# Rebalancing the slots of the image pipeline: patch-matmul split, low-half L operands, low-half V, the residual copy and the routing tail

A Trainium2 kernel in raw Bass, reviewed for correctness before it was run.

## The reference

~~~python
import numpy as np
import jax
import jax.numpy as jnp
def _softmax(x, axis=-1):
    return jax.nn.softmax(x, axis=axis)
def _gelu(x):
    return jax.nn.gelu(x, approximate=True)
def _silu(x):
    return jax.nn.silu(x)
def _sigmoid(x):
    return jax.nn.sigmoid(x)
def _layernorm(x, axis=-1, eps=1e-05):
    m = jnp.mean(x, axis=axis, keepdims=True)
    v = jnp.var(x, axis=axis, keepdims=True)
    return (x - m) / jnp.sqrt(v + eps)
def _scatter_add(tgt, idx, src, axis=0):
    return tgt.at[idx].add(src)
def _segment_sum(src, seg, n):
    return jax.ops.segment_sum(src, seg, n)
kernel_name = 'mk_vit_tower_d1_tok_img768_r4_93bbf6'
def setup_inputs(seed: int=0):
    np.random.seed(seed)
    _w = jnp.asarray
    def _rec_inputs():
        import jax
        import jax.numpy as jnp
        _rk = jax.random.key(seed)
        x = -0.00016672 + 0.999947 * jax.random.normal(jax.random.fold_in(_rk, 1), (64, 3, 224, 224), jnp.float32)
        return x
    x = _rec_inputs()
    def _L0_tok_setup():
        import jax, jax.numpy as jnp
        import numpy as np
        PATCH = 16
        def _patchify(x, p):
            B, C, H, W = x.shape
            Hp, Wp = (H // p, W // p)
            xu = x.reshape(B, C, Hp, p, Wp, p).transpose(0, 1, 2, 4, 3, 5)
            num_patches = Hp * Wp
            return xu.reshape(B, num_patches, -1)
        key = jax.random.key(seed)
        k1, k2, k3 = jax.random.split(key, 3)
        B, C, H = (64, 3, 96)
        hidden = 192
        d = C * PATCH * PATCH
        x = jax.random.normal(k1, (B, C, H, H), dtype=jnp.float32)
        W = jax.random.normal(k2, (hidden, d), dtype=jnp.float32) * 0.02
        b = jax.random.normal(k3, (hidden,), dtype=jnp.float32) * 0.02
        return {'x': x, 'W': W, 'b': b}
    _L0_tok_all = _L0_tok_setup()
    _L0_tok_in = {k: v for k, v in _L0_tok_all.items() if k in ('W', 'b')}
    del _L0_tok_all
    def _L0_attn_setup():
        import jax, jax.numpy as jnp
        import numpy as np
        import math
        B, S, E = (2, 512, 192)
        H = 12
        V = 50257
        EPS = 1e-05
        def _layernorm(x, w):
            mu = jnp.mean(x, axis=-1, keepdims=True)
            var = jnp.mean(jnp.square(x - mu), axis=-1, keepdims=True)
            return (x - mu) * jax.lax.rsqrt(var + EPS) * w
        key = jax.random.key(seed)
        ks = jax.random.split(key, 7)
        x = jax.random.normal(ks[0], (B, S, E), dtype=jnp.float32)
        e = jax.random.normal(ks[1], (B, S, E), dtype=jnp.float32)
        p = jax.random.normal(ks[2], (B, S, E), dtype=jnp.float32)
        ln_w = jnp.ones((E,), dtype=jnp.float32)
        W_qk = 0.02 * jax.random.normal(ks[3], (H, E), dtype=jnp.float32)
        W_o = 0.02 / math.sqrt(2 * 12) * jax.random.normal(ks[4], (E, H * E), dtype=jnp.float32)
        wte = 0.02 * jax.random.normal(ks[5], (V, E), dtype=jnp.float32)
        return {'x': x, 'e': e, 'p': p, 'ln_w': ln_w, 'W_qk': W_qk, 'W_o': W_o, 'wte': wte}
    _L0_attn_all = _L0_attn_setup()
    _L0_attn_in = {k: v for k, v in _L0_attn_all.items() if k in ('e', 'p', 'ln_w', 'W_qk', 'W_o', 'wte')}
    del _L0_attn_all
    def _L0_ffn_setup():
        import jax, jax.numpy as jnp
        import numpy as np
        import math
        B, S, D = (4, 1024, 192)
        E = 8
        TOP_K = 2
        H = 512
        CAP_F = 1.25
        EPS = 1e-06
        ALPHA = 1.0
        key = jax.random.key(seed)
        k0, k1, k2, k3 = jax.random.split(key, 4)
        x = jax.random.normal(k0, (B, S, D), jnp.float32)
        gate_w = jax.random.normal(k1, (E, D), jnp.float32) * 0.02
        w13 = jax.random.normal(k2, (E, 2 * H, D), jnp.float32) * 0.02
        w2 = jax.random.normal(k3, (E, D, H), jnp.float32) * 0.02
        norm_w = jnp.ones((E, D), jnp.float32)
        return {'x': x, 'gate_w': gate_w, 'w13': w13, 'w2': w2, 'norm_w': norm_w}
    _L0_ffn_all = _L0_ffn_setup()
    _L0_ffn_in = {k: v for k, v in _L0_ffn_all.items() if k in ('gate_w', 'w13', 'w2', 'norm_w')}
    del _L0_ffn_all
    return {'x': x, 'L0_tok_W': _L0_tok_in['W'], 'L0_tok_b': _L0_tok_in['b'], 'L0_attn_e': _L0_attn_in['e'], 'L0_attn_p': _L0_attn_in['p'], 'L0_attn_ln_w': _L0_attn_in['ln_w'], 'L0_attn_W_qk': _L0_attn_in['W_qk'], 'L0_attn_W_o': _L0_attn_in['W_o'], 'L0_attn_wte': _L0_attn_in['wte'], 'L0_ffn_gate_w': _L0_ffn_in['gate_w'], 'L0_ffn_w13': _L0_ffn_in['w13'], 'L0_ffn_w2': _L0_ffn_in['w2'], 'L0_ffn_norm_w': _L0_ffn_in['norm_w']}
def reference(x, L0_tok_W, L0_tok_b, L0_attn_e, L0_attn_p, L0_attn_ln_w, L0_attn_W_qk, L0_attn_W_o, L0_attn_wte, L0_ffn_gate_w, L0_ffn_w13, L0_ffn_w2, L0_ffn_norm_w):
    import jax
    import jax.numpy as jnp
    def _L0_tok_ref(x, W, b):
        import jax, jax.numpy as jnp
        import numpy as np
        PATCH = 16
        def _patchify(x, p):
            B, C, H, W = x.shape
            Hp, Wp = (H // p, W // p)
            xu = x.reshape(B, C, Hp, p, Wp, p).transpose(0, 1, 2, 4, 3, 5)
            num_patches = Hp * Wp
            return xu.reshape(B, num_patches, -1)
        patches = _patchify(x, PATCH)
        return jnp.einsum('bnd,hd->bnh', patches, W) + b
    def _L0_attn_ref(x, e, p, ln_w, W_qk, W_o, wte):
        import jax, jax.numpy as jnp
        import numpy as np
        import math
        B, S, E = (2, 512, 192)
        H = 12
        V = 50257
        EPS = 1e-05
        def _layernorm(x, w):
            mu = jnp.mean(x, axis=-1, keepdims=True)
            var = jnp.mean(jnp.square(x - mu), axis=-1, keepdims=True)
            return (x - mu) * jax.lax.rsqrt(var + EPS) * w
        xb, sb, eb = x.shape
        xn = _layernorm(x, ln_w)
        avg_wte = jnp.mean(wte, axis=0)
        Q = xn[:, None, :, :] * W_qk[None, :, None, :]
        attn = jnp.einsum('bhse,bhte->bhst', Q, Q) / math.sqrt(eb)
        causal = jnp.tril(jnp.ones((sb, sb), dtype=bool))
        attn = jnp.where(causal[None, None], attn, -jnp.inf)
        attn = jax.nn.softmax(attn, axis=-1)
        Vv = xn[:, None, :, :] - avg_wte[None, None, None, :]
        out = jnp.einsum('bhst,bhte->bhse', attn, Vv)
        N_reg = 1.0 / jnp.arange(1, sb + 1, dtype=jnp.float32)
        out = out * N_reg[None, None, :, None]
        out = out.transpose(0, 2, 1, 3).reshape(xb, sb, H * eb)
        out = out @ W_o.T
        return out
    def _L0_ffn_ref(x, gate_w, w13, w2, norm_w):
        import jax, jax.numpy as jnp
        import numpy as np
        import math
        B, S, D = (4, 1024, 192)
        E = 8
        TOP_K = 2
        H = 512
        CAP_F = 1.25
        EPS = 1e-06
        ALPHA = 1.0
        Bx, Sx, Dx = x.shape
        N = Bx * Sx
        cap = int(math.ceil(CAP_F * TOP_K * N / E))
        xf = x.reshape(N, Dx)
        logits = xf.astype(jnp.float32) @ gate_w.T
        probs = jax.nn.softmax(logits, axis=-1)
        top_p, top_i = jax.lax.top_k(probs, TOP_K)
        w = top_p / jnp.sum(top_p, axis=-1, keepdims=True)
        flat_e = top_i.reshape(-1)
        onehot = jax.nn.one_hot(flat_e, E, dtype=jnp.int32)
        pos = jnp.take_along_axis(jnp.cumsum(onehot, axis=0) - 1, flat_e[:, None], axis=1)[:, 0]
        keep = pos < cap
        didx = flat_e * cap + jnp.minimum(pos, cap - 1)
        safe = jnp.where(keep, didx, E * cap)
        x_rep = jnp.repeat(xf, TOP_K, axis=0)
        buf = jnp.zeros((E * cap + 1, Dx), x.dtype).at[safe].set(x_rep)
        buf = buf[:-1].reshape(E, cap, Dx)
        z = 2.0 * buf
        z = z * jax.lax.rsqrt(jnp.mean(z * z, axis=-1, keepdims=True) + EPS)
        z = z * norm_w[:, None, :]
        gu = jnp.einsum('ecd,ehd->ech', z, w13)
        g, u = jnp.split(gu, 2, axis=-1)
        y = buf + ALPHA * jnp.einsum('ech,edh->ecd', jax.nn.silu(g) * u, w2)
        y_tok = y.reshape(E * cap, Dx)[didx]
        cw = (w.reshape(-1) * keep.astype(w.dtype)).astype(x.dtype)
        out = (cw[:, None] * y_tok).reshape(N, TOP_K, Dx).sum(axis=1)
        return out.reshape(Bx, Sx, Dx)
    h = _L0_tok_ref(x, L0_tok_W, L0_tok_b)
    h = h + _L0_attn_ref(_layernorm(h, axis=-1), L0_attn_e, L0_attn_p, L0_attn_ln_w, L0_attn_W_qk, L0_attn_W_o, L0_attn_wte)
    h = h + _L0_ffn_ref(_layernorm(h, axis=-1), L0_ffn_gate_w, L0_ffn_w13, L0_ffn_w2, L0_ffn_norm_w)
    return h
_drawn_inputs = setup_inputs
def setup_inputs(seed=0):
    import zlib
    import numpy as np
    out = dict(_drawn_inputs(seed))
    spreads = {'L0_attn_ln_w': (1.0, 0.6), 'L0_ffn_norm_w': (1.0, 0.6)}
    factors = {'L0_attn_W_qk': 8.0,
     'L0_attn_wte': 8.0,
     'L0_ffn_gate_w': 7.256,
     'L0_ffn_w13': 6.391,
     'L0_ffn_w2': 6.391}
    for name, (base, spread) in spreads.items():
        noise = np.random.default_rng([zlib.crc32(name.encode()), seed]).standard_normal(out[name].shape)
        drawn = base * np.exp(spread * noise) if base else spread * noise
        out[name] = jnp.asarray(drawn.astype(out[name].dtype))
    for name, factor in factors.items():
        out[name] = (out[name] * factor).astype(out[name].dtype)
    return out
~~~

## The kernel before

This version passed the check below.

Parts that the change does not touch are left out, as marked.

~~~python
from contextlib import ExitStack
import concourse.bass as bass
from concourse import mybir
F32, F16, BF16 = mybir.dt.float32, mybir.dt.float16, mybir.dt.bfloat16
I32, U32 = mybir.dt.int32, mybir.dt.uint32
ALU, ACT, AX = mybir.AluOpType, mybir.ActivationFunctionType, mybir.AxisListType
IMAGES, CH, SIDE, PATCH = 64, 3, 224, 16
GRID = SIDE // PATCH
TOK = GRID * GRID
R = TOK // 2
E = 192
HEADS, PAIRS = 12, 6
VOCAB = 50257
N = IMAGES * TOK
EXPERTS, HID = 8, 512
CAP = -(-5 * 2 * N // (4 * EXPERTS))
SLOTS = EXPERTS * CAP
CHUNK = 5 * R
PER_EXPERT = CAP // CHUNK
CHUNKS = EXPERTS * PER_EXPERT
ROW = E + 4
META_N, META_SLOT, META_W = E, E + 1, E + 2
BIG = float(1 << 20)
QS = 64.0
PS = 2.0 ** 14
OS = 2.0 ** -5
WOS = 2.0 ** 8
ATT = 1.0 / (PS * OS * WOS)
W13S, W2S = 16.0, 16.0
SC = 1.0 / (QS * float(E) ** 0.5)
assert CAP % CHUNK == 0 and PER_EXPERT == 8
TOK_SLOTS = [5, 6, 7, 8, 9, 10, 11, 0, 1, 2, 3]
TOK_STEPS = [2, 1, 2, 1, 1, 1, 2, 2, 2, 1, 1]
WROWS = 14
WCHUNKS = VOCAB // 128 // WROWS
WREST = VOCAB - WCHUNKS * WROWS * 128
XCOLS = SIDE - 8
class At:
    def __init__(self, half, par):
        self.half, self.par, self.t = half, par, 2 * half + par
    def shift(self, k):
        p = self.par + k
        return At(self.half + p // 2, p % 2)
def head_at(at, h):
    return at.shift(h // HEADS), h % HEADS
def build(nc, x, tok_W, tok_b, ln_w, W_qk, W_o, wte, gate_w, w13, w2, norm_w, out):
    ctx = ExitStack()
    with ctx:
        def sb(name, shape, dt=F32):
            return ctx.enter_context(nc.sbuf_tensor(name, shape, dt))
        def sem(name):
            return ctx.enter_context(nc.semaphore(name))
        SUM = nc.dram_tensor("SUM", (N + CHUNK, E), F32).ap()
        BUF = nc.dram_tensor("BUF", (SLOTS, ROW), F32).ap()
# ... lines 55 to 83 left out
        X = sb("X", [128, GRID * SIDE + 2 * 8 * TOK])
        ximg = X[0:96, 0:GRID * SIDE].rearrange("p (m w) -> p m w", w=SIDE)
        xtok = X[0:96, GRID * SIDE:].rearrange("p (c n q) -> p c n q", c=2, q=8)
        hbuf = sb("hbuf", [R, 2, 2, E])
        st1 = sb("st1", [R, 2, 6])
        mv1 = sb("mv1", [R, 2, 2])
# ... lines 90 to 92 left out
        V = sb("V", [R, 2, 2, 2, 320], F16)
        xT = sb("xT", [128, 2, 2, TOK])
        XT = sb("XT", [128, 2, 2, 2, TOK], F16)
        L = sb("L", [128, 3, 3, TOK], F16)
        P = sb("P", [R, 4, 3 * R])
# ... lines 98 to 101 left out
        PT = sb("PT", [R, 2, 2, 2, 3 * R], F16)
        OT = sb("OT", [128, 2, 2, 3, TOK], F16)
        h2 = sb("h2", [R, 2, 2, E])
        st3 = sb("st3", [R, 2, 6])
        mv3 = sb("mv3", [R, 2, 2])
# ... lines 107 to 142 left out
        banks = ctx.enter_context(nc.psum_tensor("banks", [128, 8, 512], F32))
        pT, pOA, pOB, pPJ, pSTG, pACC = (banks[:, b, :] for b in range(2, 8))
        LG, CU = 400, 416
# ... lines 146 to 162 left out
        tok_done = sem("tok_done")
        h_done = sem("h_done")
        pre_dve = sem("pre_dve")
        pre_pool = sem("pre_pool")
# ... lines 167 to 171 left out
        xn_done = sem("xn_done")
        hcopy_done = sem("hcopy_done")
        dup_done = sem("dup_done")
        v32_done = sem("v32_done")
        vh_done = sem("vh_done")
        vl_done = sem("vl_done")
        v_ready = sem("v_ready")
        xtp_done = sem("xtp_done")
        xt32_done = sem("xt32_done")
        xth_done = sem("xth_done")
        xtl_done = sem("xtl_done")
        lhi = sem("lhi")
        l_ready = sem("l_ready")
        s_done = sem("s_done")
# ... lines 186 to 215 left out
        scattered = [sem(f"scattered{i}") for i in range(2)]
        hout_done = sem("hout_done")
        hout_out = [sem(f"hout_out{i}") for i in range(2)]
        rows_in = [sem(f"rows_in{i}") for i in range(2)]
# ... lines 220 to 285 left out
        def _(sp):
# ... lines 287 to 339 left out
            def empty_slots(first, last):
                for k in range(first, last):
                    sp.dma_start(BUF[k * CHUNK:(k + 1) * CHUNK, :].rearrange("(p r) c -> p r c", p=R), empty[:]
                                 ).then_inc(empty_out, 16)
            def step(at, nxt, main, prev, prev2):
                if nxt:
                    a = at.shift(3)
# ... lines 347 to 351 left out
                if prev2:
                    a = at.shift(-2)
                    wait_first(sp, hout_done, 2 * (a.t + 1))
                    sp.dma_start(SUM[bass.ds(a.t * TOK, TOK), :].rearrange("(h p) e -> p h e", p=R),
                                 hout[:, a.par]).then_inc(hout_out[a.par], 16)
# ... lines 357 to 381 left out
        def _(pe):
# ... lines 383 to 423 left out
            def ft(c, pc):
                wait(pe, rows_in[pc], 16 * ((c - pc) // 2 + 1) if isinstance(c, int) else c * 8 + (16 - 8 * pc))
                if not (isinstance(c, int) and c == 0):
                    wait(pe, zt_a, c)
# ... lines 428 to 433 left out
            def unit13(v, pc):
                wait(pe, r13_in[pc], 48 * ((v - pc) // 2 + 1) if isinstance(v, int) else v * 24 + (48 - 24 * pc))
                if not (isinstance(v, int) and v == 0):
                    wait(pe, u2_lo, v)
# ... lines 438 to 450 left out
            def tok(at, s):
                i = TOK_SLOTS.index(s)
                if i == 0:
                    pe.wait_ge(x_al, 9 * (at.t + 1))
                    wait(pe, h_done, at.t)
                first = sum(TOK_STEPS[:i])
                for n in range(first, first + TOK_STEPS[i]):
# ... lines 458 to 484 left out
            def sum_v(at, q):
                pe.wait_ge(pt_lo, heads(at, 2 * q + 1))
                wait(pe, ot_lo, 2 * pairs(at, q - 1))
                if q == 0:
                    pe.wait_ge(v_ready, 2 * (at.t + 1))
                p = q % 2
                terms = ((0, 0), (1, 0), (0, 1))
# ... lines 492 to 506 left out
            def project(at, q):
# ... lines 508 to 518 left out
                if q == PAIRS - 1:
                    mm.then_inc(pj_done, 1)
            def step(at, nxt, main, prev, prev2):
                for s in range(HEADS):
                    a, h = head_at(at, s - 4)
# ... lines 524 to 605 left out
            def chunk(c, pc, i, e, pe_, nxt, unit):
# ... lines 607 to 616 left out
                if unit:
                    unit2(c + PER_EXPERT, pc)
                if nxt is not None:
                    pe.wait_ge(zt_a, c + 2)
                    pe.wait_ge(zt_b, c + 2)
# ... lines 622 to 628 left out
        def _(sc):
# ... lines 630 to 670 left out
            def high_l(at, h):
# ... lines 672 to 674 left out
                for k, ab in ((0, 0), (2, 1)):
                    sc.activation(L[:, h % 3, k, :], xT[:, at.par, ab, :], ACT.Copy, scale=q2[:, ab, h:h + 1]).then_inc(lhi, 1)
            def turned(at, k, there):
                if there:
                    a, h = head_at(at, k)
                    sc.wait_ge(t_done, heads(a, h))
                    sc.activation(PT[:, (h // 2) % 2, 0, h % 2, :], pT[0:R, 0:3 * R], ACT.Copy).then_inc(pt_hi, 1)
            def step(at, nxt, main, prev, prev2):
                for s in range(HEADS):
                    if (main if s < HEADS - 1 else nxt):
                        high_l(*head_at(at, s + 1))
                    turned(at, s - 4, main if s >= 4 else prev)
                    a, h = head_at(at, s - 1)
                    if (main if s >= 1 else prev):
                        sc.wait_ge(nm_ready, heads(a, h))
                        for half in (0, 1):
# ... lines 691 to 693 left out
                    q = (s - 6) // 2
                    if s % 2 == 0 and (main if q >= 0 else prev):
                        a, k = at.shift(q // PAIRS), q % PAIRS
                        sc.wait_ge(ot_done, pairs(a, k))
# ... lines 698 to 700 left out
                    if nxt and s >= 3:
                        a = at.shift(3)
                        if not (isinstance(a.t, int) and a.t >= IMAGES):
                            align(a, s - 3)
                    if prev2 and s == 2:
                        a = at.shift(-2)
                        sc.wait_ge(route, 15 * a.t + 6)
                        sc.activation(edif[:], dif[:], ACT.Exp).then_inc(e_done, 1)
                    if nxt and s == 9:
# ... lines 710 to 713 left out
                        sc.activation(XT[:, a.par, 0], stg, ACT.Copy).then_inc(xth_done, 1)
                    if prev and s == 11:
                        a = at.shift(-1)
                        sc.wait_ge(ftp_done, a.t + 1)
                        sc.activation(xfT[:, 0, :], pSTG[:, 0:TOK], ACT.Copy).then_inc(xfT_done, 1)
                        sc.activation(xfT[0:64, 1, :], pSTG[0:64, TOK:2 * TOK], ACT.Copy).then_inc(xfT_done, 1)
                    if prev and s == 10:
                        a = at.shift(-1)
                        sc.wait_ge(z32_done, 2 * (a.t + 1))
                        if not (isinstance(a.half, int) and a.half == 0):
                            sc.wait_ge(scattered[a.par], 64 * a.half)
                        sc.activation(zrow[:, a.par, :, 0:E // 2].bitcast(F16), z32[:], ACT.Copy).then_inc(zh_done, 1)
            over_steps(sc, step)
            def silu(q, k):
                sc.wait_ge(gu_done, q + 1)
                if not (isinstance(q, int) and q < 2):
                    wait(sc, mul_done, q - 1)
                sc.activation(sg[:, k % 2, :], banks[:, 2 * (k % 2), 0:CHUNK], ACT.Silu, scale=1.0 / W13S).then_inc(silu_done, 1)
# ... lines 732 to 741 left out
            def chunk(c, pc, i, e, pe_, nxt, unit):
                silu(4 * c + 1, 1)
                high_a(4 * c + 1, pc, 1)
                if nxt is not None:
                    z_parts(c + 1, 1 - pc)
                silu(4 * c + 2, 0)
# ... lines 748 to 753 left out
                high_a(4 * c + 3, pc, 3)
                if nxt is not None:
                    silu(4 * c + 4, 0)
                    high_a(4 * c + 4, 1 - pc, 0)
                if not (isinstance(c, int) and c < 2):
                    wait(sc, y_out[pc], 40 * c - 40 * pc)
                sc.wait_ge(meta_ready, 2 * (c + 1))
# ... lines 761 to 768 left out
        def _(ve):
# ... lines 770 to 794 left out
                                            scalar=nwT[:, ab, bass.ds(e, 1)], in1=w13t[:, pe_, 2 * ab, bass.ds(blk * 128, 128)],
                                            op0=ALU.mult, op1=ALU.subtract).then_inc(u13_lo, 1)
            def unit2(v, pc, pe_, i):
                ve.wait_ge(u2_hi, v + 1)
                hi, lo = (w2t[:, pe_, n, bass.ds(i, 1), 96 * pc:96 * pc + 96].rearrange("p o d -> p (o d)") for n in (0, 1))
                ve.scalar_tensor_tensor(out=lo, in0=prep[:, 0:96], scalar=W2S, in1=hi,
                                        op0=ALU.mult, op1=ALU.subtract).then_inc(u2_lo, 1)
            for v in range(PER_EXPERT):
                unit13(v, 0, v, 0)
                unit2(v, v % 2, 0, v // 2)
                for _ in range(2):
                    wte_rows()
            while wte_next[0] < WCHUNKS:
                wte_rows()
            def softmax_max(at, h):
                ve.wait_ge(s_done, heads(at, h))
                for half in (0, 1):
                    ve.tensor_reduce(mx[:, h % 2, half:half + 1], banks[0:R, h % 2, R * half:R * half + R * (half + 1)],
                                     AX.X, ALU.max).then_inc(max_done, 1)
            def low_l(at, h):
                n = 2 * heads(at, h)
                ve.wait_ge(lhi, n)
                if h == 0:
                    ve.wait_ge(xt32_done, at.t + 1)
                Lh = L[:, h % 3]
                ve.scalar_tensor_tensor(out=Lh[:, 1, :], in0=xT[:, at.par, 0, :], scalar=q2[:, 0, h:h + 1], in1=Lh[:, 0, :],
                                        op0=ALU.mult, op1=ALU.subtract)
                ve.scalar_tensor_tensor(out=Lh[64:128, 2, :], in0=xT[64:128, at.par, 1, :], scalar=q2[64:128, 1, h:h + 1],
                                        in1=Lh[64:128, 2, :], op0=ALU.mult, op1=ALU.subtract).then_inc(l_ready, 1)
            def turned(at, k, there):
                if there:
                    a, h = head_at(at, k)
                    ve.wait_ge(pt_hi, heads(a, h))
                    ve.tensor_tensor(PT[:, (h // 2) % 2, 1, h % 2, :], pT[0:R, 0:3 * R], PT[:, (h // 2) % 2, 0, h % 2, :],
                                     ALU.subtract).then_inc(pt_lo, 1)
            def lg(half):
                return pSTG[0:R, LG + 8 * half:LG + 8 * half + 8]
            def step(at, nxt, main, prev, prev2):
                up, down, past = at.shift(1), at.shift(-1), at.shift(-2)
                rt = 15 * past.t + 1
                for s in range(HEADS):
                    a, h = head_at(at, s - 1)
                    soft = (main if s >= 1 else prev)
                    if soft:
                        softmax_max(a, h)
                    a2, h_ = head_at(at, s - 2)
                    if (main if s >= 2 else prev):
                        ve.wait_ge(exp_done, 2 * heads(a2, h_))
                        ve.reciprocal(rinv[:, h_ % 4, :], sums[:, h_ % 4, :]).then_inc(r_ready, 1)
                    if soft:
                        ve.wait_ge(max_done, 2 * heads(a, h))
                        ve.tensor_scalar(nm[:, h % 2, :], mx[:, h % 2, :], -SC, None, ALU.mult).then_inc(nm_ready, 1)
                    if (main if s < HEADS - 1 else nxt):
                        low_l(*head_at(at, s + 1))
                    turned(at, s - 4, main if s >= 4 else prev)
                    if prev and s == 6:
                        ve.wait_ge(hcopy_done, down.t + 1)
                        ve.wait_ge(pj_done, down.t + 1)
                        ve.scalar_tensor_tensor(out=h2[:, down.par].rearrange("p a e -> p (a e)"), in0=pPJ[0:R, 0:2 * E],
                                                scalar=ATT, in1=h2[:, down.par].rearrange("p a e -> p (a e)"),
                                                op0=ALU.mult, op1=ALU.add).then_inc(h2_done, 1)
                    if prev and s == 6:
                        ve.wait_ge(h2_done, down.t + 1)
                        for half in (0, 1):
                            ve.bn_stats(st3[:, half, :], h2[:, down.par, half, :]).then_inc(bn3, 1)
                    if prev and s == 7:
                        wait_first(ve, bn3, 2 * (down.t + 1))
                        for half in (0, 1):
                            ve.bn_aggr(mv3[:, half, :], st3[:, half, :]).then_inc(stat3, 1)
                    if prev and s == 8:
                        ve.wait_ge(r3_done, down.t + 1)
                        for half in (0, 1):
                            ve.tensor_scalar(xf[:, down.par, half, :], h2[:, down.par, half, :], mv3[:, half, 0:1],
                                             pw3[:, 1, half:half + 1], ALU.subtract, ALU.mult).then_inc(xf_done, 1)
                    if prev and s == 9:
                        ve.wait_ge(xf_done, 2 * (down.t + 1))
                        ve.wait_ge(zs_done, down.t + 1)
                        wait(ve, zl_done, 2 * down.t)
                        for half in (0, 1):
                            ve.tensor_scalar(z32[:, half, :], xf[:, down.par, half, :], pw3[:, 6, half:half + 1],
                                             None, ALU.mult).then_inc(z32_done, 1)
                    if prev and s == 11:
                        ve.wait_ge(zh_done, down.t + 1)
                        zr = zrow[:, down.par, :, 0:E].bitcast(F16)
                        ve.tensor_tensor(zr[:, :, 256:384], z32[:, :, 0:128], zr[:, :, 0:128], ALU.subtract).then_inc(zl_done, 1)
                        ve.tensor_tensor(zr[:, :, E:256], z32[:, :, 128:E], zr[:, :, 128:E], ALU.subtract).then_inc(zl_done, 1)
                    if nxt and s == 4:
                        ve.wait_ge(tok_done, up.t + 1)
                        wait(ve, hcopy_done, up.t - 1)
                        if isinstance(up.t, int) and up.t == 0:
                            ve.wait_ge(bc_in, 32)
                        ve.tensor_tensor(hbuf[:, up.par], pACC[0:R, 0:2 * E].rearrange("p (a e) -> p a e", a=2),
                                         btok[:].rearrange("p (o e) -> p o e", o=1).to_broadcast([R, 2, E]), ALU.add).then_inc(h_done, 1)
                    if nxt and s == 5:
                        ve.wait_ge(h_done, up.t + 1)
                        for half in (0, 1):
                            ve.bn_stats(st1[:, half, :], hbuf[:, up.par, half, :]).then_inc(pre_dve, 1)
                        wait_first(ve, pre_dve, 2 * (up.t + 1))
                        for half in (0, 1):
                            ve.bn_aggr(mv1[:, half, :], st1[:, half, :]).then_inc(stat1, 1)
                    if nxt and s == 7:
                        ve.wait_ge(r1_done, up.t + 1)
                        wait(ve, xn_done, 3 * up.t)
                        wait(ve, v32_done, up.t)
                        wait(ve, xtp_done, up.t)
                        for half in (0, 1):
                            ve.tensor_scalar(xn[:, half, 0:E], hbuf[:, up.par, half, :], mv1[:, half, 0:1],
                                             pw1[:, 5, half:half + 1], ALU.subtract, ALU.mult).then_inc(xn_done, 1)
                        ve.wait_ge(xn_done, 3 * up.t + 2)
                        ve.tensor_tensor(xn[:, :, 0:E], xn[:, :, 0:E], lnw[:].rearrange("p (o e) -> p o e", o=1).to_broadcast([R, 2, E]),
                                         ALU.mult).then_inc(xn_done, 1)
                    if nxt and s == 10:
                        ve.wait_ge(xth_done, up.t + 1)
                        ve.tensor_tensor(XT[:, up.par, 1], pSTG[:, 0:2 * TOK].rearrange("p (a s) -> p a s", a=2), XT[:, up.par, 0],
                                         ALU.subtract).then_inc(xtl_done, 1)
                    if nxt and s == 10:
                        ve.wait_ge(vh_done, up.t + 1)
                        ve.tensor_tensor(V[:, up.par, 1, :, 0:E], V32[:], V[:, up.par, 0, :, 0:E], ALU.subtract).then_inc(vl_done, 1)
                    if prev2:
                        if s == 0:
                            wait_first(ve, lg_done, past.t + 1)
                            for half in (0, 1):
                                ve.max(top[:, half, :], lg(half)).then_inc(route, 1)
                        if s == 1:
                            wait_first(ve, route, rt + 2)
                            for half in (0, 1):
                                ve.max_index(topi[:, half, :], top[:, half, :], lg(half)).then_inc(route, 1)
                            ve.tensor_tensor(dif[:], top[:, :, 1], top[:, :, 0], ALU.subtract).then_inc(route, 1)
                        if s == 2:
                            ve.wait_ge(route, rt + 5)
                            ve.tensor_copy(topf[:], topi[:, :, 0:2]).then_inc(route, 1)
                        if s == 3:
                            ve.wait_ge(route, rt + 6)
                            for half in (0, 1):
                                ve.tensor_tensor(oh[:, half], iota8[:].rearrange("p (o e) -> p o e", o=1).to_broadcast([R, 2, EXPERTS]),
                                                 topf[:, half].rearrange("p (k o) -> p k o", o=1).to_broadcast([R, 2, EXPERTS]),
                                                 ALU.is_equal).then_inc(route, 1)
                            ve.wait_ge(e_done, past.t + 1)
                            ve.tensor_scalar(eden[:], edif[:], 1.0, None, ALU.add).then_inc(route, 1)
                        if s == 4:
                            ve.wait_ge(route, rt + 9)
                            wait(ve, meta_done, 2 * past.t)
                            ve.tensor_tensor(both[:], oh[:, :, 0, :], oh[:, :, 1, :], ALU.add).then_inc(both_done, 1)
                            ve.reciprocal(wk[:, :, 0], eden[:]).then_inc(route, 1)
                        if s == 5:
                            ve.wait_ge(route, rt + 10)
                            ve.tensor_tensor(wk[:, :, 1], edif[:], wk[:, :, 0], ALU.mult).then_inc(route, 1)
                        if s == 6:
                            ve.wait_ge(cu_done, past.t + 1)
                            ve.tensor_tensor(place[:], pSTG[0:R, CU:CU + 16].rearrange("p (a b) -> p a b", a=2),
                                             base[:].rearrange("p (o e) -> p o e", o=1).to_broadcast([R, 2, EXPERTS]), ALU.add).then_inc(route, 1)
                            ve.wait_ge(route, rt + 12)
                            ve.tensor_tensor(base[:], pSTG[0:R, CU + 16:CU + 24], base[:], ALU.add).then_inc(route, 1)
                            ve.tensor_tensor(over[:], place[:], limit[:].rearrange("p (o e) -> p o e", o=1).to_broadcast([R, 2, EXPERTS]),
                                             ALU.is_ge).then_inc(route, 1)
                        if s == 7:
                            ve.wait_ge(route, rt + 14)
                            ve.scalar_tensor_tensor(out=place[:], in0=over[:], scalar=BIG, in1=place[:], op0=ALU.mult, op1=ALU.add
                                                    ).then_inc(route, 1)
                            ve.wait_ge(route, rt + 15)
                            wait(ve, slot_done, 7 * past.t)
                            for k in (0, 1):
                                ve.tensor_tensor(picked[:, :, k, :], oh[:, :, k, :], place[:], ALU.mult).then_inc(slot_done, 1)
                        if s == 8:
                            ve.wait_ge(slot_done, 7 * past.t + 2)
                            ve.tensor_reduce(slot[:], picked[:], AX.X, ALU.add).then_inc(slot_done, 1)
                            ve.wait_ge(slot_done, 7 * past.t + 3)
                            if not (isinstance(past.half, int) and past.half == 0):
                                ve.wait_ge(scattered[past.par], 64 * past.half)
                            ve.tensor_copy(sloti[:, past.par], slot[:]).then_inc(slot_done, 1)
                            for half in (0, 1):
                                ve.scalar_tensor_tensor(out=kept[:, half, :], in0=slot[:, half, :], scalar=BIG, in1=wk[:, half, :],
                                                        op0=ALU.is_lt, op1=ALU.mult).then_inc(slot_done, 1)
                        if s == 9:
                            ve.wait_ge(slot_done, 7 * past.t + 6)
                            ve.tensor_tensor(kw[:], kept[:, :, 0], kept[:, :, 1], ALU.add).then_inc(slot_done, 1)
                        if s == 10:
                            ve.wait_ge(slot_done, 7 * past.t + 7)
                            if not (isinstance(past.half, int) and past.half == 0):
                                ve.wait_ge(hout_out[past.par], 16 * past.half)
                            for half in (0, 1):
                                ve.scalar_tensor_tensor(out=hout[:, past.par, half, :], in0=xf[:, past.par, half, :], scalar=kw[:, half:half + 1],
                                                        in1=h2[:, past.par, half, :], op0=ALU.mult, op1=ALU.add).then_inc(hout_done, 1)
                    q = (s - 6) // 2
                    if s % 2 == 0 and (main if q >= 0 else prev):
                        a, k = at.shift(q // PAIRS), q % PAIRS
                        ve.wait_ge(ot_hi, 2 * pairs(a, k))
                        ve.scalar_tensor_tensor(out=OT[:, k % 2, 1, 0:2, :].rearrange("p h s -> p (h s)"), in0=pOA[:, 0:2 * TOK], scalar=OS,
                                                in1=OT[:, k % 2, 0, 0:2, :].rearrange("p h s -> p (h s)"),
                                                op0=ALU.mult, op1=ALU.subtract).then_inc(ot_lo, 1)
                        ve.scalar_tensor_tensor(out=OT[:, k % 2, 1, 2, :], in0=pOB[:, 0:TOK], scalar=OS, in1=OT[:, k % 2, 0, 2, :],
                                                op0=ALU.mult, op1=ALU.subtract).then_inc(ot_lo, 1)
            over_steps(ve, step)
            def z_rest(c, pc):
                ve.wait_ge(ft_done, c + 1)
                ve.tensor_copy(zT[:, pc, 2, :], zbank[:, 1024:1024 + CHUNK]).then_inc(zt_b, 1)
                wait(ve, first_done, 2 * c)
                ve.tensor_tensor(isfirst[:, pc, :], rows[:, pc, :, META_SLOT], slotid[:], ALU.is_equal).then_inc(first_done, 1)
                ve.wait_ge(first_done, 2 * c + 1)
                ve.tensor_scalar(slotid[:], slotid[:], float(CHUNK), None, ALU.add).then_inc(first_done, 1)
            def gate(q, k):
                ve.wait_ge(silu_done, q + 1)
                if not (isinstance(q, int) and q < 2):
                    wait(ve, a_lo, q - 1)
                ve.tensor_tensor(a32[:, k % 2, :], banks[:, 2 * (k % 2) + 1, 0:CHUNK], sg[:, k % 2, :], ALU.mult).then_inc(mul_done, 1)
# ... lines 1000 to 1005 left out
            def chunk(c, pc, i, e, pe_, nxt, unit):
                gate(4 * c + 1, 1)
                if nxt is not None:
                    z_rest(c + 1, 1 - pc)
                low_a(4 * c + 1, pc, 1)
# ... lines 1011 to 1017 left out
                low_a(4 * c + 3, pc, 3)
                if nxt is not None:
                    gate(4 * c + 4, 0)
                    low_a(4 * c + 4, 1 - pc, 0)
            over_chunks(ve, chunk)
        @block.gpsimd
        def _(po):
# ... lines 1025 to 1066 left out
            def step(at, nxt, main, prev, prev2):
                up, down, past = at.shift(1), at.shift(-1), at.shift(-2)
                for s in range(HEADS):
                    a, h = head_at(at, s - 2)
                    if (main if s >= 2 else prev):
                        wait_first(po, r_ready, heads(a, h))
                        for half in (0, 1):
                            cols = slice(R * half, R * half + R * (half + 1))
                            po.tensor_scalar(P[:, h % 4, cols], P[:, h % 4, cols], rinv[:, h % 4, half:half + 1],
                                             nreg[:, half:half + 1], ALU.mult, ALU.mult).then_inc(n_done, 1)
                    if prev and s == 7:
                        wait_first(po, stat3, 2 * (down.t + 1))
                        v = mv3[:, :, 1]
                        own = Order(post_pool, 5 * down.t)
                        own(po.tensor_scalar(pw3[:, 0, :], v, 1e-5, None, ALU.add))
                        po.tensor_tensor(pw3[:, 1, :], pw3[:, 0, :], halfneg[:, 0:2], ALU.pow).then_inc(r3_done, 1)
                        wait_first(po, r3_done, down.t + 1)
                        own(po.tensor_tensor(pw3[:, 2, :], pw3[:, 1, :], pw3[:, 1, :], ALU.mult))
                        own(po.tensor_tensor(pw3[:, 3, :], pw3[:, 2, :], v, ALU.mult))
# ... lines 1086 to 1088 left out
                    if nxt and s == 6:
                        wait_first(po, stat1, 2 * (up.t + 1))
                        v = mv1[:, :, 1]
                        own = Order(pre_pool, 6 * up.t)
                        own(po.tensor_scalar(pw1[:, 0, :], v, 1e-5, None, ALU.add))
                        own(po.tensor_tensor(pw1[:, 1, :], pw1[:, 0, :], halfneg[:, 0:2], ALU.pow))
                        own(po.tensor_tensor(pw1[:, 2, :], pw1[:, 1, :], pw1[:, 1, :], ALU.mult))
                        own(po.tensor_tensor(pw1[:, 3, :], pw1[:, 2, :], v, ALU.mult))
                        own(po.tensor_scalar(pw1[:, 2, :], pw1[:, 3, :], 1e-5, None, ALU.add))
                        own(po.tensor_tensor(pw1[:, 4, :], pw1[:, 2, :], halfneg[:, 0:2], ALU.pow))
                        po.tensor_tensor(pw1[:, 5, :], pw1[:, 4, :], pw1[:, 1, :], ALU.mult).then_inc(r1_done, 1)
                    if nxt and s == 8:
                        wait_first(po, xn_done, 3 * (up.t + 1))
                        po.tensor_copy(xn[:, :, E:256], xn[:, :, 128:E]).then_inc(dup_done, 1)
                        wait_first(po, vl_done, up.t)
                        po.tensor_tensor(V32[:], xn[:, :, 0:E], avg[:].rearrange("p (o e) -> p o e", o=1).to_broadcast([R, 2, E]),
                                         ALU.subtract).then_inc(v32_done, 1)
                    if nxt and s == 9:
                        wait_first(po, v32_done, up.t + 1)
                        wait_first(po, ot_done, PAIRS * (up.t - 1))
                        po.tensor_copy(V[:, up.par, 0, :, 0:E], V32[:]).then_inc(vh_done, 1)
                        po.tensor_copy(V[:, up.par, 0, :, 256:320], V32[:, :, 128:E]).then_inc(v_ready, 1)
                    if nxt and s == 11:
                        wait_first(po, vl_done, up.t + 1)
                        po.tensor_copy(V[:, up.par, 1, :, 256:320], V[:, up.par, 1, :, 128:E]).then_inc(v_ready, 1)
                    if main and s == 11:
                        wait_first(po, h_done, at.t + 1)
                        if prev2:
                            wait_first(po, hout_done, 2 * (past.t + 1))
                        po.tensor_copy(h2[:, at.par], hbuf[:, at.par]).then_inc(hcopy_done, 1)
                    if isinstance(at.t, int) and at.t == 1 and s == 11:
                        wait_first(po, empty_out, 16 * CHUNKS)
                    if prev2 and s == 9:
                        wait_first(po, slot_done, 7 * past.t + 4)
                        po.tensor_copy(zrow[:, past.par, :, META_N], tokid[:])
                        po.tensor_copy(zrow[:, past.par, :, META_SLOT], slot[:, :, 0])
                        po.tensor_copy(zrow[:, past.par, :, META_W:META_W + 2], wk[:]).then_inc(meta_done, 1)
                        wait_first(po, meta_done, 2 * past.t + 1)
                        po.tensor_scalar(tokid[:], tokid[:], float(TOK), None, ALU.add).then_inc(meta_done, 1)
                        wait_first(po, zl_done, 2 * (past.t + 1))
                        for half in (0, 1):
                            for k in (0, 1):
                                po.indirect_dma_start(BUF, bass.IndirectOffsetOnAxis(ap=sloti[:, past.par, half, k:k + 1], axis=0),
                                                      zrow[:, past.par, half, :], None, bounds_check=SLOTS - 1,
                                                      oob_is_err=False).then_inc(scattered[past.par], 16)
            over_steps(po, step)
            def meta(c, pc):
                wait_first(po, first_done, 2 * c + 1)
                own = Order(meta_step, 4 * c)
                own(po.tensor_scalar(eq[:, 1, :], isfirst[:, pc, :], -1.0, 1.0, ALU.mult, ALU.add))
                own(po.tensor_tensor(eq[:, 2, :], isfirst[:, pc, :], rows[:, pc, :, META_W], ALU.mult))
                own(po.tensor_tensor(eq[:, 0, :], eq[:, 1, :], rows[:, pc, :, META_W + 1], ALU.mult))
                own(po.tensor_tensor(eq[:, 2, :], eq[:, 2, :], eq[:, 0, :], ALU.add))
                if not (isinstance(c, int) and c < 2):
                    wait_first(po, y_out[pc], 40 * c - 40 * pc)
                po.tensor_copy(desti[:, pc, :, 0], rows[:, pc, :, META_N]).then_inc(meta_ready, 1)
                po.tensor_scalar(cw[:, pc, :], eq[:, 2, :], 1.0 / (W13S * W2S), None, ALU.mult).then_inc(meta_ready, 1)
            meta(0, 0)
            def chunk(c, pc, i, e, pe_, nxt, unit):
# ... lines 1148 to 1150 left out
                for m in range(5):
                    po.indirect_dma_start(SUM, bass.IndirectOffsetOnAxis(ap=desti[:, pc, m, :], axis=0), yout[:, pc, m, :], None,
                                          bounds_check=N + CHUNK - 1, oob_is_err=True, compute_op=ALU.add).then_inc(y_out[pc], 16)
                if nxt is not None:
                    meta(c + 1, 1 - pc)
            for p in (0, 1):
                po.wait_ge(hout_out[p], 16 * (IMAGES // 2))
            over_chunks(po, chunk)
_INS = ["x", "L0_tok_W", "L0_tok_b", "L0_attn_ln_w", "L0_attn_W_qk", "L0_attn_W_o", "L0_attn_wte",
        "L0_ffn_gate_w", "L0_ffn_w13", "L0_ffn_w2", "L0_ffn_norm_w"]
def kernel(**inputs):
# ... lines 1162 to 1167 left out
    for name in _INS:
        a = np.ascontiguousarray(inputs[name])
        arrays[name] = a
        args.append(nc.dram_tensor(name, a.shape, mb.dt.from_np(a.dtype), kind="ExternalInput").ap())
    args.append(nc.dram_tensor("out", (IMAGES, TOK, E), mb.dt.float32, kind="ExternalOutput").ap())
# ... lines 1173 to 1176 left out
~~~

## The change

The change evens out work across the twelve slots of an image step. The patch matmuls are distributed differently over their eleven slots. The first low-part L operation starts as soon as its own high part exists, instead of waiting for both high parts. On VectorE the low half of V and the end of the routing chain move one slot later. On GpSimd the V duplication and the `h2` copy move from slot 11 to slot 0 of the following step, and the scatter moves from slot 9 to slot 10.

~~~diff
--- before.py
+++ after.py
@@ -29,9 +29,9 @@
 W13S, W2S = 16.0, 16.0
 SC = 1.0 / (QS * float(E) ** 0.5)
 assert CAP % CHUNK == 0 and PER_EXPERT == 8
 TOK_SLOTS = [5, 6, 7, 8, 9, 10, 11, 0, 1, 2, 3]
-TOK_STEPS = [2, 1, 2, 1, 1, 1, 2, 2, 2, 1, 1]
+TOK_STEPS = [2, 2, 2, 1, 2, 1, 2, 1, 1, 1, 1]
 WROWS = 14
 WCHUNKS = VOCAB // 128 // WROWS
 WREST = VOCAB - WCHUNKS * WROWS * 128
 XCOLS = SIDE - 8
@@ -812,14 +812,15 @@
                     ve.tensor_reduce(mx[:, h % 2, half:half + 1], banks[0:R, h % 2, R * half:R * half + R * (half + 1)],
                                      AX.X, ALU.max).then_inc(max_done, 1)
             def low_l(at, h):
                 n = 2 * heads(at, h)
-                ve.wait_ge(lhi, n)
+                ve.wait_ge(lhi, n - 1)
                 if h == 0:
                     ve.wait_ge(xt32_done, at.t + 1)
                 Lh = L[:, h % 3]
                 ve.scalar_tensor_tensor(out=Lh[:, 1, :], in0=xT[:, at.par, 0, :], scalar=q2[:, 0, h:h + 1], in1=Lh[:, 0, :],
                                         op0=ALU.mult, op1=ALU.subtract)
+                ve.wait_ge(lhi, n)
                 ve.scalar_tensor_tensor(out=Lh[64:128, 2, :], in0=xT[64:128, at.par, 1, :], scalar=q2[64:128, 1, h:h + 1],
                                         in1=Lh[64:128, 2, :], op0=ALU.mult, op1=ALU.subtract).then_inc(l_ready, 1)
             def turned(at, k, there):
                 if there:
@@ -906,9 +907,9 @@
                     if nxt and s == 10:
                         ve.wait_ge(xth_done, up.t + 1)
                         ve.tensor_tensor(XT[:, up.par, 1], pSTG[:, 0:2 * TOK].rearrange("p (a s) -> p a s", a=2), XT[:, up.par, 0],
                                          ALU.subtract).then_inc(xtl_done, 1)
-                    if nxt and s == 10:
+                    if nxt and s == 11:
                         ve.wait_ge(vh_done, up.t + 1)
                         ve.tensor_tensor(V[:, up.par, 1, :, 0:E], V32[:], V[:, up.par, 0, :, 0:E], ALU.subtract).then_inc(vl_done, 1)
                     if prev2:
                         if s == 0:
@@ -954,9 +955,9 @@
                             ve.wait_ge(route, rt + 15)
                             wait(ve, slot_done, 7 * past.t)
                             for k in (0, 1):
                                 ve.tensor_tensor(picked[:, :, k, :], oh[:, :, k, :], place[:], ALU.mult).then_inc(slot_done, 1)
-                        if s == 8:
+                        if s == 9:
                             ve.wait_ge(slot_done, 7 * past.t + 2)
                             ve.tensor_reduce(slot[:], picked[:], AX.X, ALU.add).then_inc(slot_done, 1)
                             ve.wait_ge(slot_done, 7 * past.t + 3)
                             if not (isinstance(past.half, int) and past.half == 0):
@@ -964,12 +965,12 @@
                             ve.tensor_copy(sloti[:, past.par], slot[:]).then_inc(slot_done, 1)
                             for half in (0, 1):
                                 ve.scalar_tensor_tensor(out=kept[:, half, :], in0=slot[:, half, :], scalar=BIG, in1=wk[:, half, :],
                                                         op0=ALU.is_lt, op1=ALU.mult).then_inc(slot_done, 1)
-                        if s == 9:
+                        if s == 10:
                             ve.wait_ge(slot_done, 7 * past.t + 6)
                             ve.tensor_tensor(kw[:], kept[:, :, 0], kept[:, :, 1], ALU.add).then_inc(slot_done, 1)
-                        if s == 10:
+                        if s == 11:
                             ve.wait_ge(slot_done, 7 * past.t + 7)
                             if not (isinstance(past.half, int) and past.half == 0):
                                 ve.wait_ge(hout_out[past.par], 16 * past.half)
                             for half in (0, 1):
@@ -1107,19 +1108,19 @@
                         wait_first(po, v32_done, up.t + 1)
                         wait_first(po, ot_done, PAIRS * (up.t - 1))
                         po.tensor_copy(V[:, up.par, 0, :, 0:E], V32[:]).then_inc(vh_done, 1)
                         po.tensor_copy(V[:, up.par, 0, :, 256:320], V32[:, :, 128:E]).then_inc(v_ready, 1)
-                    if nxt and s == 11:
-                        wait_first(po, vl_done, up.t + 1)
-                        po.tensor_copy(V[:, up.par, 1, :, 256:320], V[:, up.par, 1, :, 128:E]).then_inc(v_ready, 1)
-                    if main and s == 11:
-                        wait_first(po, h_done, at.t + 1)
-                        if prev2:
-                            wait_first(po, hout_done, 2 * (past.t + 1))
-                        po.tensor_copy(h2[:, at.par], hbuf[:, at.par]).then_inc(hcopy_done, 1)
+                    if main and s == 0:
+                        wait_first(po, vl_done, at.t + 1)
+                        po.tensor_copy(V[:, at.par, 1, :, 256:320], V[:, at.par, 1, :, 128:E]).then_inc(v_ready, 1)
+                    if prev and s == 0:
+                        wait_first(po, h_done, down.t + 1)
+                        if not (isinstance(down.t, int) and down.t < 2):
+                            wait_first(po, hout_done, 2 * (down.t - 1))
+                        po.tensor_copy(h2[:, down.par], hbuf[:, down.par]).then_inc(hcopy_done, 1)
                     if isinstance(at.t, int) and at.t == 1 and s == 11:
                         wait_first(po, empty_out, 16 * CHUNKS)
-                    if prev2 and s == 9:
+                    if prev2 and s == 10:
                         wait_first(po, slot_done, 7 * past.t + 4)
                         po.tensor_copy(zrow[:, past.par, :, META_N], tokid[:])
                         po.tensor_copy(zrow[:, past.par, :, META_SLOT], slot[:, :, 0])
                         po.tensor_copy(zrow[:, past.par, :, META_W:META_W + 2], wk[:]).then_inc(meta_done, 1)
~~~

## The check

The check is the build for the chip, then a run in the instruction-level simulator with its race detector on. The run must end, and the outputs must be finite and agree with the reference within bounds. The ways it can end:

A. it passes
B. a data race: two accesses to the same memory (SBUF, PSUM or DRAM) that nothing orders, a PSUM bank conflict among them
C. a semaphore race: a wait that different increments can meet, or an increment or clear that is not ordered with a wait and can change what the wait sees
D. deadlock or hang: instructions wait on each other for ever, whether the build finds the cycle, the simulator stops, or the run times out
E. NaN or inf turns up in an output or on the way
F. wrong values: finite, but they differ from the reference by more than the check allows
G. a read of memory that was never written or still holds another tile's data, or an access out of bounds
H. the build refuses the kernel: no space, an operand or instruction that the hardware rules do not allow, or a check of the builder such as low-precision accumulation
I. the chip stops the program with an error

## The review, before the run

Write t for the step's image. Then `up` = t+1, `down` = t-1 and `past` = t-2.

**`h2` copy (highest risk).**
- It moves from `main and s == 11` to `prev and s == 0`, one step later and for the same image.
- The old guard was `2 * (past.t + 1)` with past = image-2. The new guard is `2 * (down.t - 1)`, which is the same count in terms of the copied image.
- The last reader of `h2[:, down.par]` is `hout` of image t-3, now at slot 11 of step t-1. The required value 2(t-2) covers exactly images 0..t-3.
- Images 0 and 1 skip the wait. If image 1 is symbolic, the threshold is 0 and harmless.
- `hbuf` is rewritten at VectorE slot 4 of step t, behind `wait(ve, hcopy_done, up.t - 1)`. That needs t copies, and the last is GpSimd slot 0 of the same step.
- Slot 0 waits only on `r_ready` (VectorE slot 0) and on VectorE work from step t-1 or earlier. There is no cycle.
- The consumer still waits `hcopy_done, down.t + 1` at slot 6. Image 63 is copied at step 64, where `prev` holds.

**V.**
- VectorE's low half at slot 11 waits `vh_done`, which GpSimd raises at slot 9 after `ot_done` covers image t-1. The parity's old PE reads are therefore finished.
- The duplicate now runs at `main and s == 0` behind `vl_done, at.t + 1`.
- `v_ready` still gets hi(t), lo(t), hi(t+1), lo(t+1), all from GpSimd and in that order. `pe.wait_ge(v_ready, 2 * (at.t + 1))` therefore cannot be met early.
- `V32` is rewritten only after `vl_done, up.t`. Image 0 has its low half from step -1 and its duplicate at step 0.

**Split wait on `lhi`.**
- ScalarE is the only incrementer. `k=0` brings it to n-1 and `k=2` to n.
- The first VectorE operation reads `Lh[:, 0]` and writes `Lh[:, 1]`, while ScalarE may be writing `Lh[:, 2]`. These columns are disjoint.
- The second operation touches row 2 after `ve.wait_ge(lhi, n)`, so `l_ready` still implies both ScalarE writes.
- ScalarE's reuse wait for `L` lies in omitted lines ahead of both activations. If it holds for n, it holds for n-1.

**Routing tail.**
- `slot_done` increments keep their order: 2 `picked`, `slot`, `sloti`, 2 `kept`, `kw`, so 7 per image. Waits at +2, +3, +4, +6 and +7 match.
- GpSimd's scatter at slot 10 waits +4, raised at VectorE slot 9.
- That +4 follows `scattered[past.par], 64 * past.half`, so `sloti` and the metadata columns of `zrow` are free.
- `slot` and `wk` are single buffers read by GpSimd. VectorE's slot 4 wait `meta_done, 2 * past.t` still precedes the next write of either.
- `hout` at slot 11 reads `xf[past.par]`. That parity is next written at slot 8 of the following step.
- ScalarE's next write of that `zrow` parity waits `64 * a.half`, which includes this scatter.
- SP waits for `hout_done` slightly later. Nothing VectorE needs before then depends on SP's next image load.

**Patch matmuls.**
- Old and new `TOK_STEPS` each hold 11 entries summing to 16. The sequence of n is unchanged on an in-order engine.
- The opening waits on `x_al` and `h_done` stay at `i == 0`, and the last matmul still falls in slot 3 before VectorE's slot 4 wait on `tok_done`. The accumulation order in `pACC` is unaffected.

**Other checks.**
- At slots 9 to 11 each new cross-engine wait points to an earlier slot: `vh_done` to GpSimd 9, `slot_done` to VectorE 9.
- No operand shape, dtype, arithmetic or DMA count changes, so numerics and initialised memory stay as they were.

Least trusted: the slot 0 `h2` copy with its shifted index and first-image guard, together with omitted PE and ScalarE lines that might rely on the old slot. The counts close on everything visible.

A 92%, B 3%, C 1%, D 2%, E 0.3%, F 0.7%, G 0.3%, H 0.5%, I 0.2%

Forecast: A

## The result

The version passed the check.

## Which parts matter

Each of these was run through the same check:

- the change without its part at lines 816 to 816 (from `ve.wait_ge(lhi, n)`) of the kernel before: passed the check
- the change without its part at lines 822 to 822 (from `ve.scalar_tensor_tensor(out=Lh[64:128, 2, :], in0=xT[64:128, at.par, 1`) of the kernel before: failed with a data race ("RaceCondition: Single-core race (core 0) / READ(L) without proper synchronization with prior op WRITE(L) which is Activation instruction #84, but this READ is only synchronized with Activation instructions through #83. / Prior Instruction I-8185 : ACT Activation out=[dt.float16@L_set+392:[[1764, 128], [1, 196]]] in=[dt.float32@xT_set+196:[[784, 128], [1, 196]], 0, dt.float32@q2_set+12:[[24, 128], [1, 1]], 0] func=ActivationFunctionType.Copy  update:S[lhi]++1")
- the change without its part at lines 968 to 1121 (from `if s == 9:`) of the kernel before: passed the check

## Why

In this account t is the image of the current step, so `up` = t+1, `down` = t-1 and `past` = t-2.

**Split wait in `low_l`: the place the runs decide.**
- ScalarE's `high_l` writes `L[:, h % 3, 0, :]` and then `L[:, h % 3, 2, :]`, and each write adds 1 to `lhi`. After both, the count is n.
- Of `L`, the first VectorE operation reads only row 0 and writes row 1, so `ve.wait_ge(lhi, n - 1)` is enough for it.
- The second operation reads row 2 through `in1=Lh[64:128, 2, :]`. It needs the added `ve.wait_ge(lhi, n)`.
- With that second wait left out, the run failed with a data race on a READ of L: "WRITE(L) which is Activation instruction #84, but this READ is only synchronized with Activation instructions through #83".
- The printed output `L_set+392` is two rows of 196, which is row 2 of set 0. `q2_set+12` is the column for ab = 1, h = 0. The unprotected access is therefore the second high part.
- With the first wait left at n, the check also passed. The relaxation to n-1 is optional for correctness; once it is made, the second wait is not.

**`h2` copy at slot 0.**
- The buffer `h2[:, down.par]` was last read by `hout` for image t-3, at VectorE slot 11 of step t-1. That makes 2(t-2) increments, which is what `wait_first(po, hout_done, 2 * (down.t - 1))` asks for.
- `hbuf` of the same parity is rewritten at VectorE slot 4 of step t, behind `wait(ve, hcopy_done, up.t - 1)`. That value is t copies, images 0 to t-1, so it includes the copy made at slot 0.
- Keeping the old expression `2 * (past.t + 1)` would ask for image t-2. VectorE raises that at slot 11 of step t, after its slot 4. In code order GpSimd would stand at slot 0 and VectorE could get no further than slot 4, where it needs the copy. The two would wait on each other (not run).

**V.**
- The duplicate reads `V[:, at.par, 1, :, 128:E]` after `wait_first(po, vl_done, at.t + 1)`, raised at VectorE slot 11 of step t-1.
- In the printed code GpSimd alone raises `v_ready`, with the high duplicate before the low one, so a count of `2 * (at.t + 1)` implies both.
- Keeping `up.t + 1` at slot 0 would ask for an image whose low half VectorE makes only at slot 11 of that step (not run).

**Routing tail.**
- `slot_done` still gains 7 per image in the same order: two for `picked`, one each for `slot` and `sloti`, two for `kept`, one for `kw`.
- GpSimd's wait for +4 still means that `sloti` is written.
- `wait(ve, meta_done, 2 * past.t)` at slot 4 still precedes the next write of `slot` and `wk`.
- With lines 968 to 1121 left as before, the check passed. The later slots for `kw`, `hout`, the scatter and the two GpSimd copies are therefore a matter of schedule.

**Patch matmuls.** Both `TOK_STEPS` lists have 11 entries that sum to 16, so the order of n does not change.

**Not settled.** The new `TOK_STEPS`, the later low half of V and the later `slot` reduction were not left out one at a time. The moves in lines 968 to 1121 were reverted only together. The run with both `lhi` waits shows no race, but the slips described for `h2` and V rest on reading.

## On a chip

The pass does not show whether the new slots save time on a chip. The Trainium skill page "SBUF — State Buffer" says that a VectorE instruction with two SBUF inputs and a GpSimd instruction that reads SBUF contend, the second to issue being blocked until the first finishes, so the copies moved to slot 0 may meet different contention there. No chip run is shown.

## The review in hindsight

The forecast was right. The deciding step on the split wait was to pair each read with its own increment: "The second operation touches row 2 after `ve.wait_ge(lhi, n)`". The run without that line raced on exactly this read.

The `h2` argument was also sound. It re-derived the guard as a count of images (2(t-2) covers 0..t-3) and checked that slot 0 waits only on VectorE work that comes earlier in code order.

The review named that copy the least trusted place. The runs reverted it only together with its neighbours, and that version passed too, so they neither confirm nor challenge the ranking. The one line whose removal was shown to break the kernel is the second `lhi` wait, which the review treated briefly but correctly.

## What to carry to other kernels

When one wait is split so that the first consumer starts early, list which increment covers each operand, and check that the full count is waited for before the first operation that touches the later operand. Here, leaving out that second wait gave a data race, while leaving the first wait at its old value changed nothing in the check. When work moves to the next step of a pipeline, rewrite each threshold as "images finished so far", and check that the engine raising it can get there before it needs the moved work.
